# A change to a kernel

A Trainium2 kernel in Tile for eight cores. Each change is traced through the code before it is run; then its result is given, and at the end why.

## The inputs

From the reference program:

~~~python
kernel_name = 'mk_adj_resnorm_d2_adj_256_fabafa'
def setup_float32(seed: int = 0):
    np.random.seed(seed)
    _w = jnp.asarray
    def _rec_inputs():
        import jax
        import jax.numpy as jnp
        _gk = jax.random.key(0)
        x = -0.0002928 + 1 * jax.random.normal(jax.random.fold_in(_gk, 1), (16, 1024, 256), jnp.float32)
        _a = jax.random.bernoulli(jax.random.fold_in(_gk, 2), 0.03125, (1024, 1024))
        _a = jnp.logical_or(_a, jnp.swapaxes(_a, -1, -2))
        _a = jnp.logical_or(_a, jnp.eye(1024, dtype=bool))
        _af = _a.astype(jnp.float32)
        _af = _af * jax.random.uniform(jax.random.fold_in(_gk, 3), (1024, 1024), jnp.float32, 0.05, 5.06092)
        adj = _af
        return x, adj
    x, adj = _rec_inputs()
    def _L0_gnn_setup():
        import jax, jax.numpy as jnp
        import numpy as np
        HEADS = 4
        key = jax.random.key(0)
        k1, k2, k3 = jax.random.split(key, 3)
        B, N, C = (16, 1024, 256)
        x = jax.random.normal(k1, (B, N, C), dtype=jnp.float32)
        para = jnp.ones((1, C, 32, 32), dtype=jnp.float32)
        adj = jax.random.normal(k2, (N, N), dtype=jnp.float32)
        kv_w = jax.random.normal(k3, (C, 2 * C), dtype=jnp.float32) * 0.02
        return {'x': x, 'para': para, 'adj': adj, 'kv_w': kv_w}
    _L0_gnn_all = _L0_gnn_setup()
    _L0_gnn_in = {k: v for k, v in _L0_gnn_all.items() if k in ('para', 'kv_w', )}
    del _L0_gnn_all
    def _L1_gnn_setup():
        import jax, jax.numpy as jnp
        import numpy as np
        EPS = 1e-05
        def _batchnorm(x, gamma, beta):
            mu = jnp.mean(x, axis=0)
            var = jnp.var(x, axis=0)
            return (x - mu) * jax.lax.rsqrt(var + EPS) * gamma + beta
        key = jax.random.key(0)
        ks = jax.random.split(key, 4)
        b, n, d, h, o = (32, 2048, 256, 512, 256)
        features = jax.random.normal(ks[0], (b, n, d), dtype=jnp.float32)
        A = jax.random.uniform(ks[1], (n, n), dtype=jnp.float32)
        lim1 = float(np.sqrt(6.0 / (d + h)))
        W1 = jax.random.uniform(ks[2], (h, d), minval=-lim1, maxval=lim1, dtype=jnp.float32)
        b1 = jnp.zeros((h,), jnp.float32)
        lim2 = float(np.sqrt(6.0 / (h + o)))
        W2 = jax.random.uniform(ks[3], (o, h), minval=-lim2, maxval=lim2, dtype=jnp.float32)
        b2 = jnp.zeros((o,), jnp.float32)
        g1 = jnp.ones((h,), jnp.float32)
        be1 = jnp.zeros((h,), jnp.float32)
        g2 = jnp.ones((o,), jnp.float32)
        be2 = jnp.zeros((o,), jnp.float32)
        return {'features': features, 'A': A, 'W1': W1, 'b1': b1, 'g1': g1, 'be1': be1, 'W2': W2, 'b2': b2, 'g2': g2, 'be2': be2}
    _L1_gnn_all = _L1_gnn_setup()
    _L1_gnn_in = {k: v for k, v in _L1_gnn_all.items() if k in ('W1', 'b1', 'g1', 'be1', 'W2', 'b2', 'g2', 'be2', )}
    del _L1_gnn_all
    return {
        "x": x,
        "adj": adj,
        "L0_gnn_para": _L0_gnn_in["para"],
        "L0_gnn_kv_w": _L0_gnn_in["kv_w"],
        "L1_gnn_W1": _L1_gnn_in["W1"],
        "L1_gnn_b1": _L1_gnn_in["b1"],
        "L1_gnn_g1": _L1_gnn_in["g1"],
        "L1_gnn_be1": _L1_gnn_in["be1"],
        "L1_gnn_W2": _L1_gnn_in["W2"],
        "L1_gnn_b2": _L1_gnn_in["b2"],
        "L1_gnn_g2": _L1_gnn_in["g2"],
        "L1_gnn_be2": _L1_gnn_in["be2"],
    }
def setup_inputs():
    return {k: jnp.asarray(v).astype(jnp.bfloat16) for k, v in setup_float32(0).items()}
~~~

## The kernel

This version passes the check below. Parts that the changes do not touch are left out, as marked.

~~~python
# ... lines 1 to 5 stand in the diff
    PhysicalAddress,
    get_dma_mask_from_physical,
    logical_to_physical_core_id,
)
from concourse.masks import make_identity
NODE = TRN2_NUM_CORES_PER_NODE
BF = mybir.dt.bfloat16
F32 = mybir.dt.float32
ACT = mybir.ActivationFunctionType
ALU = mybir.AluOpType
AX = mybir.AxisListType
B = 2
N = 1024
C = 256
T = 8
H = 4
# ... lines 22 to 28 stand in the diff
    return {"x": (("core_a", "core_b", "hbm"), None, None)}
def kernel(tc, ins, outs):
# ... lines 31 to 41 stand in the diff
        nc.vector.memset(eps_t[:], EPS)
        x1 = keep.tile([128, B, T, C], BF, name="x1")
        W1T = keep.tile([128, 2, HID], BF, name="W1T")
        W2T = keep.tile([128, 4, C], BF, name="W2T")
        g1 = keep.tile([128, 4], BF, name="g1")
        be1 = keep.tile([128, 4], BF, name="be1")
        g2 = keep.tile([128, 2], BF, name="g2")
# ... lines 49 to 55 stand in the diff
            AT = ep.tile([128, T, N], BF, name="AT")
            para = ep.tile([128, 2, N], BF, name="para")
            kvw = ep.tile([128, 2, 2 * C], BF, name="kvw")
            kT = ep.tile([128, B, 2, N], BF, name="kT")
# ... lines 60 to 70 stand in the diff
            av = adj_d.rearrange("(t p) m -> p t m", p=128)
# ... lines 72 to 81 stand in the diff
                )
            nc.sync.dma_start_transpose(out=W1T[:], in_=ins["L1_gnn_W1"][:, :])
            nc.sync.dma_start_transpose(out=W2T[:], in_=ins["L1_gnn_W2"][:, :])
            nc.sync.dma_start(out=g1[:], in_=ins["L1_gnn_g1"].rearrange("(k p) -> p k", p=128))
            nc.sync.dma_start(out=be1[:], in_=ins["L1_gnn_be1"].rearrange("(k p) -> p k", p=128))
            nc.sync.dma_start(out=g2[:], in_=ins["L1_gnn_g2"].rearrange("(k p) -> p k", p=128))
# ... lines 88 to 343 stand in the diff
            nc.vector.memset(trip[:], float(B * N))
            for i in range(nt):
                nc.vector.bn_aggr(mv[:, i, :], st[:, i, :, :])
            nc.vector.tensor_copy(trip[:, :, 1], mv[:, :, 0])
            nc.vector.tensor_scalar(out=trip[:, :, 2], in0=mv[:, :, 1], scalar1=float(B * N), scalar2=None, op0=ALU.mult)
            slots = keep.tile([128, 8, nt, 3], F32, name=f"slots{name}")
            with tc.collective(replica_groups=[list(range(8))], shared_outs=[slots[:]], sems=1) as cc:
                inc = cc.remote_dma_broadcast_einops(
                    slots[:].rearrange("p r n k -> p r (n k)"), trip[:].rearrange("p n k -> p (n k)"),
                    remote_sem=cc.sems[0], repeat="R p f -> S p R f",
                )
                cc.wait_inc(cc.sems[0], inc, acquire=[slots[:]])
            gm = keep.tile([128, nt, 2], F32, name=f"gm{name}")
            for i in range(nt):
                nc.vector.bn_aggr(gm[:, i, :], slots[:, :, i, :])
            return gm
        def scale_shift(gm, g, be, nt, name):
            sd = keep.tile([128, nt], F32, name=f"sd{name}")
            nc.scalar.activation(out=sd[:], in_=gm[:, :, 1], func=ACT.Sqrt, bias=eps_t[:, 0:1])
            nc.vector.reciprocal(sd[:], sd[:])
            s = keep.tile([128, nt], F32, name=f"s{name}")
            t = keep.tile([128, nt], F32, name=f"t{name}")
            nc.vector.tensor_tensor(out=s[:], in0=sd[:], in1=g[:], op=ALU.mult)
            nc.vector.tensor_tensor(out=t[:], in0=gm[:, :, 0], in1=s[:], op=ALU.mult)
            nc.vector.tensor_tensor(out=t[:], in0=be[:], in1=t[:], op=ALU.subtract)
            return s, t
        gm1 = exchange(st1[:], 4, 2 * B, "a")
        s1, t1 = scale_shift(gm1, g1, be1, 4, "a")
        with tc.sbuf_pool(name="late", bufs=1) as lp, tc.sbuf_pool(name="lw", bufs=3) as lw:
            parts = [lp.tile([128, 8, PT_, C], BF, name=f"part{i}") for i in range(PIECES)]
            hr = lp.tile([128, 4, B, N], BF, name="hr")
            oraw = lp.tile([128, 2, B * N], BF, name="oraw")
            yT = lp.tile([128, 2, B * N], BF, name="yT")
            fin = [lp.tile([128, PT_, C], BF, name=f"fin{i}") for i in range(PIECES)]
            st2 = lp.tile([128, 2, 4, 6], F32, name="st2")
            hv = hraw[:].rearrange("p h b n -> p h (b n)")
            hrv = hr[:].rearrange("p h b n -> p h (b n)")
            for ch in range(4):
                sl = slice(ch * 512, (ch + 1) * 512)
                for ht in range(4):
                    if ht < 2:
                        nc.scalar.activation(
                            out=hrv[:, ht, sl], in_=hv[:, ht, sl], func=ACT.Relu, scale=s1[:, ht : ht + 1],
                            bias=t1[:, ht : ht + 1],
                        )
                    else:
                        tmp = lw.tile([128, 512], BF, name="tmp")
                        nc.vector.tensor_scalar(
                            out=tmp[:], in0=hv[:, ht, sl], scalar1=s1[:, ht : ht + 1], scalar2=t1[:, ht : ht + 1],
                            op0=ALU.mult, op1=ALU.add,
                        )
                        nc.vector.tensor_scalar(out=hrv[:, ht, sl], in0=tmp[:], scalar1=0.0, scalar2=None, op0=ALU.max)
                for ot in range(2):
                    ps = misc()
                    for k in range(4):
                        nc.tensor.matmul(
                            ps[:], lhsT=W2T[:, k, ot * 128 : (ot + 1) * 128], rhs=hrv[:, k, sl],
                            start=(k == 0), stop=(k == 3),
                        )
                    nc.vector.bn_stats(st2[:, ot, ch, :], ps[:])
                    nc.scalar.copy(out=oraw[:, ot, sl], in_=ps[:])
            gm2 = exchange(st2[:], 2, 4, "b")
            s2, t2 = scale_shift(gm2, g2, be2, 2, "b")
            x1v = x1[:].rearrange("p b t c -> p (b t) c")
            with tc.collective(
                replica_groups=[list(range(8))], shared_outs=[p[:] for p in parts], sems=PIECES
            ) as cc:
                for pc in range(PIECES):
                    sl = slice(pc * 512, (pc + 1) * 512)
                    for ot in range(2):
                        nc.vector.tensor_scalar(
                            out=yT[:, ot, sl], in0=oraw[:, ot, sl], scalar1=s2[:, ot : ot + 1],
                            scalar2=t2[:, ot : ot + 1], op0=ALU.mult, op1=ALU.add,
                        )
                    ps2 = [misc((128, 2, C)) for _ in range(2)]
                    s6 = lw.tile([128, PT_, 6], F32, name="s6l")
                    mv = lw.tile([128, PT_, 2], F32, name="mvl")
                    for i in range(PT_):
                        tt = pc * PT_ + i
                        p = ps2[i // 2][:, i % 2, :]
                        nc.tensor.matmul(p, lhsT=ident[:], rhs=x1v[:, tt, :], start=(i % 2 == 0), stop=False)
                        for ot in range(2):
                            nc.tensor.matmul(
                                ps2[i // 2][:, i % 2, ot * 128 : (ot + 1) * 128],
                                lhsT=yT[:, ot, tt * 128 : (tt + 1) * 128], rhs=ident[:], start=False,
                                stop=(i % 2 == 1 and ot == 1),
                            )
                    for i in range(PT_):
                        nc.vector.bn_stats(s6[:, i, :], ps2[i // 2][:, i % 2, :])
                        nc.vector.bn_aggr(mv[:, i, :], s6[:, i, :])
                    sd = lw.tile([128, PT_], F32, name="sdl")
                    nm = lw.tile([128, PT_], F32, name="nml")
                    nc.scalar.activation(out=sd[:], in_=mv[:, :, 1], func=ACT.Sqrt, bias=eps_t[:, 0:1])
                    nc.vector.reciprocal(sd[:], sd[:])
                    nc.vector.scalar_tensor_tensor(
                        out=nm[:], in0=mv[:, :, 0], scalar=-1.0, in1=sd[:], op0=ALU.mult, op1=ALU.mult
                    )
                    for i in range(PT_):
                        p = ps2[i // 2][:, i % 2, :]
                        nc.scalar.activation(
                            out=fin[pc][:, i, :], in_=p, func=ACT.Identity, scale=sd[:, i : i + 1], bias=nm[:, i : i + 1]
                        )
                for arm in tc.SwitchCoreId([mybir.EngineType.Pool], n=2 * NODE):
# ... lines 447 to 453 left out
                    dst = logical_to_physical_core_id(lg - rank, arm.node_id_4, trn_type="TRN2")
                    mask = get_dma_mask_from_physical(arm.pa.phys, dst)
                    pa = PhysicalAddress.from_phys(dst)
                    for i in range(PIECES):
                        cc.remote_dma_fused(
                            [
                                remote_transfer(
                                    dst_ids=[DstId(rid=pa.rid, pnc=pa.pnc)], dma_engine_mask=mask,
                                    remote_sem=cc.sems[i].sem, src=fin[i][:], dst=parts[i][:, rank, :, :],
# ... lines 463 to 467 left out
            with tc.If(pid == 0):
                k = 0
                for i in range(PIECES):
                    for r in range(8):
                        src = fin[i][:] if r == 0 else parts[i][:, r, :, :]
                        eng = nc.sync if k % 2 == 0 else nc.scalar
                        k += 1
                        eng.dma_start(out=ov[:, r, i * PT_ : (i + 1) * PT_, :], in_=src)
def recv_total(arm):
    lg0 = arm.logical % NODE - arm.logical % 8
    dst = logical_to_physical_core_id(lg0, arm.node_id_4, trn_type="TRN2")
    total = 0
    for r in range(1, 8):
        src = logical_to_physical_core_id(lg0 + r, arm.node_id_4, trn_type="TRN2")
        total += bin(get_dma_mask_from_physical(src, dst)).count("1")
    return total
~~~

## The check

Each version is built for the chip and then run in the instruction-level simulator with its race detector on. The run must end, and the outputs must be finite and agree with the reference within bounds. A version can fail by a data race, a semaphore race, a deadlock, NaN or inf, wrong values, a read of memory that it has not written, or a refusal by the build. The simulator fills memory that was never written with NaN and refuses most reads of bytes that still belong to an earlier tile. Tile gives a tile its slot at its first write; tiles of one tag take their slots in the order in which the code first writes them, while other ready work may be reordered; a deadlock over slots is found when the kernel is built.

## Change 1, to the kernel above

~~~diff
--- before.py
+++ after.py
@@ -1,5 +1,5 @@
 import numpy as np
-from concourse import bass, mybir
+from concourse import dve_ops, mybir
 from concourse.kernels.custom_comms.operand import DstId, remote_transfer
 from concourse.libnrt import (
     TRN2_NUM_CORES_PER_NODE,
@@ -22,7 +22,8 @@
 HD = 64
 HID = 512
 EPS = 1e-5
-SM_SCALE = 2.0 * (1.0 + 1e-6) / (np.sqrt(HD) + 1e-6)
+FMAX = 3.4028234e38
+SM_SCALE = 1.0 * (1.0 + 1e-6) / (np.sqrt(HD) + 1e-6)
 PIECES = 4
 PT_ = B * T // PIECES
 def input_shard_spec():
@@ -31,11 +32,16 @@
     nc = tc.nc
     out = outs[0]
     x_d, adj_d = ins["x"], ins["adj"]
+    ET = mybir.EngineType
     with tc.sbuf_pool(name="keep", bufs=1) as keep, tc.psum_pool(name="psx", bufs=2) as psx, tc.psum_pool(
         name="pso", bufs=1
     ) as pso, tc.psum_pool(name="psm", bufs=2) as psm:
         def misc(shape=(128, 512), dt=F32):
             return psm.tile(list(shape), dt, name="misc")
+        def xtile():
+            return psx.tile([128, 2, 512], F32, name="X")
+        def otile():
+            return pso.tile([128, 2, 4, 128], F32, name="O")
         ident = keep.tile([128, 128], BF, name="ident")
         make_identity(nc, ident[:])
         eps_t = keep.tile([128, 1], F32, name="eps_t")
@@ -49,7 +55,7 @@
         be2 = keep.tile([128, 2], BF, name="be2")
         hraw = keep.tile([128, 4, B, N], BF, name="hraw")
         st1 = keep.tile([128, 4, 2 * B, 6], F32, name="st1")
-        with tc.sbuf_pool(name="early", bufs=1) as ep, tc.sbuf_pool(name="work", bufs=3) as wp:
+        with tc.sbuf_pool(name="early", bufs=1) as ep, tc.sbuf_pool(name="work", bufs=2) as wp:
             xs = ep.tile([128, B, T, C], BF, name="xs")
             xT = ep.tile([128, B, 2, N], BF, name="xT")
             adj = ep.tile([128, T, N], BF, name="adj")
@@ -60,11 +66,10 @@
             qT = ep.tile([128, B, 2, N], BF, name="qT")
             va = ep.tile([128, B, T, H, HD + 1], BF, name="va")
             att = ep.tile([128, B, T, C], BF, name="att")
-            yy = ep.tile([128, B, T, C], BF, name="yy")
             fs = ep.tile([128, B, T, C], BF, name="fs")
             aggT = ep.tile([128, B, 2, N], BF, name="aggT")
             drow = ep.tile([128, N], F32, name="drow")
-            rec = ep.tile([128, B, H, T], F32, name="rec")
+            rec = ep.tile([128, B, 2, 2, 2, 4], F32, name="rec")
             nc.sync.dma_start_transpose(out=xT[:, 0, :, :], in_=x_d[0, :, :])
             nc.scalar.dma_start(out=kvw[:], in_=ins["L0_gnn_kv_w"].rearrange("(k p) o -> p k o", p=128))
             nc.scalar.dma_start(out=xs[:, 0, :, :], in_=x_d[0, :, :].rearrange("(t p) c -> p t c", p=128))
@@ -72,10 +77,10 @@
             for i in range(4):
                 nc.sync.dma_start(out=adj[:, 2 * i : 2 * i + 2, :], in_=av[:, 2 * i : 2 * i + 2, :])
             nc.sync.dma_start_transpose(out=xT[:, 1, :, :], in_=x_d[1, :, :])
-            nc.scalar.dma_start(out=xs[:, 1, :, :], in_=x_d[1, :, :].rearrange("(t p) c -> p t c", p=128))
-            nc.scalar.dma_start(
+            nc.sync.dma_start(
                 out=para[:], in_=ins["L0_gnn_para"].rearrange("a (k p) h w -> p (a k) (h w)", p=128)
             )
+            nc.sync.dma_start(out=xs[:, 1, :, :], in_=x_d[1, :, :].rearrange("(t p) c -> p t c", p=128))
             for i in range(4):
                 nc.sync.dma_start_transpose(
                     out=AT[:, :, i * 256 : (i + 1) * 256], in_=adj_d[i * 256 : (i + 1) * 256, :]
@@ -88,256 +93,340 @@
             nc.sync.dma_start(out=be2[:], in_=ins["L1_gnn_be2"].rearrange("(k p) -> p k", p=128))
             invc = ep.tile([128, 128], BF, name="invc")
             nc.vector.memset(invc[:], 1.0 / C)
+            invh = ep.tile([128, 128], BF, name="invh")
+            nc.vector.memset(invh[:], 0.5 / C)
             onec = ep.tile([128, 1], BF, name="onec")
             nc.vector.memset(onec[:], 1.0)
+            warm = fs[:, 0, 0:2, :].rearrange("p t c -> p (t c)")
+            nc.gpsimd.memset(warm, 0.0)
+            mhalf = ep.tile([128, T], F32, name="mhalf")
+            nc.vector.memset(mhalf[:], -0.5)
+            ones_f = ep.tile([128, 128], F32, name="ones_f")
+            nc.gpsimd.memset(ones_f[:], 1.0)
             nc.gpsimd.memset(va[:, :, :, :, HD : HD + 1], 1.0)
             cn = ep.tile([128, B, T], F32, name="cn")
             ncn = ep.tile([128, B, T], F32, name="ncn")
-            crow, chalf, W = {}, {}, {}
-            def channel_mean(b):
-                crow[b] = wp.tile([128, N], F32, name="crow", bufs=1)
-                chalf[b] = wp.tile([128, N], F32, name="chalf", bufs=1)
-                for hf in range(2):
-                    ps = misc()
+            crow, W = {}, {}
+            def mm(out_ap, lhsT, rhs, start, stop):
+                nc.tensor.matmul(out_ap, lhsT=lhsT, rhs=rhs, start=start, stop=stop)
+            def rowmean(ps, b, w):
+                for hf in range(2):
                     for k in range(2):
-                        nc.tensor.matmul(
-                            ps[:], lhsT=invc[:], rhs=xT[:, b, k, hf * 512 : (hf + 1) * 512],
-                            start=(k == 0), stop=(k == 1),
-                        )
-                    sl = slice(hf * 512, (hf + 1) * 512)
-                    nc.scalar.copy(out=crow[b][:, sl], in_=ps[:])
-                    nc.vector.tensor_scalar(out=chalf[b][:, sl], in0=ps[:], scalar1=0.5, scalar2=None, op0=ALU.mult)
+                        mm(ps[:, hf, :], w[:], xT[:, b, k, hf * 512 : (hf + 1) * 512], k == 0, k == 1)
+            def colmean(b, neg):
                 pc = misc()
                 for t in range(T):
                     for k in range(2):
-                        nc.tensor.matmul(
-                            pc[:, t : t + 1], lhsT=xT[:, b, k, t * 128 : (t + 1) * 128], rhs=invc[:, 0:1],
-                            start=(t == 0 and k == 0), stop=(t == T - 1 and k == 1),
+                        mm(
+                            pc[:, t : t + 1], xT[:, b, k, t * 128 : (t + 1) * 128], invc[:, 0:1],
+                            t == 0 and k == 0, t == T - 1 and k == 1,
                         )
                 nc.vector.tensor_copy(cn[:, b, :], pc[:, 0:T])
-                nc.vector.tensor_scalar(out=ncn[:, b, :], in0=pc[:, 0:T], scalar1=-1.0, scalar2=None, op0=ALU.mult)
-            def w_tile(b, t, abs_on_act, mult_on_pool):
+                nc.vector.tensor_scalar(out=ncn[:, b, :], in0=pc[:, 0:T], scalar1=neg, scalar2=None, op0=ALU.mult)
+            def q_evac(b, ct, hf, ps_ap):
+                sl = slice(hf * 512, (hf + 1) * 512)
+                nc.vector.custom_op(
+                    dve_ops.TENSOR_MUL_SAT, out=qT[:, b, ct, sl], in0=ps_ap, in1=para[:, ct, sl], s0=FMAX, s1=0.0
+                )
+            def kT_mm(ps_ap, b, hp, hf):
+                for k in range(2):
+                    mm(ps_ap, kvw[:, k, hp * 128 : (hp + 1) * 128], xT[:, b, k, hf * 512 : (hf + 1) * 512], k == 0, k == 1)
+            def v_piece(b, t2):
+                ps = misc((128, 2, C))
+                for i in range(2):
+                    for k in range(2):
+                        mm(
+                            ps[:, i, :], xT[:, b, k, (2 * t2 + i) * 128 : (2 * t2 + i + 1) * 128],
+                            kvw[:, k, C : 2 * C], i == 0 and k == 0, i == 1 and k == 1,
+                        )
+                nc.vector.tensor_copy(
+                    va[:, b, 2 * t2 : 2 * t2 + 2, :, 0:HD], ps[:].rearrange("p t (h d) -> p t h d", h=H)
+                )
+            def kT_piece(b, hp, hf):
+                ps = misc()
+                kT_mm(ps[:], b, hp, hf)
+                nc.vector.tensor_copy(kT[:, b, hp, hf * 512 : (hf + 1) * 512], ps[:])
+            def w0_tile(t, abs_on_act):
                 sg = wp.tile([128, N], BF, name="sg")
-                u = wp.tile([128, N], F32, name="u", bufs=2)
-                W[b, t] = wp.tile([128, N], BF, name="W", bufs=12)
+                u = wp.tile([128, N], F32, name="u")
+                W[0, t] = wp.tile([128, N], BF, name="W", bufs=9)
                 if abs_on_act:
-                    nc.scalar.activation(out=u[:], in_=crow[b][:], func=ACT.Abs, bias=ncn[:, b, t : t + 1])
+                    nc.scalar.activation(out=u[:], in_=crow[0][:], func=ACT.Abs, bias=ncn[:, 0, t : t + 1])
                     nc.scalar.activation(out=sg[:], in_=u[:], func=ACT.Sigmoid, scale=-1.0)
                 else:
                     nc.vector.scalar_tensor_tensor(
-                        out=u[:], in0=crow[b][:], scalar=cn[:, b, t : t + 1], in1=chalf[b][:],
+                        out=u[:], in0=crow[0][:], scalar=cn[:, 0, t : t + 1],
+                        in1=chalf0[:].rearrange("p h n -> p (h n)"), op0=ALU.min, op1=ALU.subtract,
+                    )
+                    nc.scalar.activation(out=sg[:], in_=u[:], func=ACT.Sigmoid, scale=2.0, bias=ncn[:, 0, t : t + 1])
+                nc.vector.tensor_tensor(out=W[0, t][:], in0=sg[:], in1=adj[:, t, :], op=ALU.mult)
+            U1 = {}
+            def u1_tile(t, on_pool):
+                if on_pool:
+                    u = wp.tile([128, N], F32, name="up")
+                    nc.gpsimd.tensor_scalar(
+                        out=u[:], in0=crow[1][:], scalar1=cn[:, 1, t : t + 1], scalar2=2.0, op0=ALU.min, op1=ALU.mult
+                    )
+                    nc.gpsimd.tensor_tensor(out=u[:], in0=u[:], in1=crow[1][:], op=ALU.subtract)
+                    U1[t] = (u, 0.5)
+                else:
+                    u = wp.tile([128, N], F32, name="u")
+                    nc.vector.scalar_tensor_tensor(
+                        out=u[:], in0=crow[1][:], scalar=cn[:, 1, t : t + 1], in1=chalf1[:],
                         op0=ALU.min, op1=ALU.subtract,
                     )
-                    nc.scalar.activation(out=sg[:], in_=u[:], func=ACT.Sigmoid, scale=2.0, bias=ncn[:, b, t : t + 1])
-                eng = nc.gpsimd if mult_on_pool else nc.vector
-                eng.tensor_tensor(out=W[b, t][:], in0=sg[:], in1=adj[:, t, :], op=ALU.mult)
-            def kv(b):
-                for hp in range(2):
-                    for hf in range(2):
-                        ps = misc()
-                        for k in range(2):
-                            nc.tensor.matmul(
-                                ps[:], lhsT=kvw[:, k, hp * 128 : (hp + 1) * 128],
-                                rhs=xT[:, b, k, hf * 512 : (hf + 1) * 512], start=(k == 0), stop=(k == 1),
-                            )
-                        nc.any.tensor_copy(kT[:, b, hp, hf * 512 : (hf + 1) * 512], ps[:])
-                for t2 in range(4):
-                    ps = misc((128, 2, C))
-                    for i in range(2):
-                        for k in range(2):
-                            nc.tensor.matmul(
-                                ps[:, i, :], lhsT=xT[:, b, k, (2 * t2 + i) * 128 : (2 * t2 + i + 1) * 128],
-                                rhs=kvw[:, k, C : 2 * C], start=(i == 0 and k == 0), stop=(i == 1 and k == 1),
-                            )
-                    nc.any.tensor_copy(
-                        va[:, b, 2 * t2 : 2 * t2 + 2, :, 0:HD],
-                        ps[:].rearrange("p t (h d) -> p t h d", h=H),
-                    )
-            def q_evac(b, ct, hf, ps_ap):
-                sl = slice(hf * 512, (hf + 1) * 512)
-                qr = wp.tile([128, 512], BF, name="qr")
-                nc.vector.tensor_tensor(out=qr[:], in0=ps_ap, in1=para[:, ct, sl], op=ALU.mult)
-                nc.vector.tensor_scalar(out=qT[:, b, ct, sl], in0=qr[:], scalar1=0.0, scalar2=None, op0=ALU.max)
-            channel_mean(0)
-            for t in range(T):
-                w_tile(0, t, abs_on_act=(t % 2 == 0), mult_on_pool=(t in (2, 5)))
-            gx = [psx.tile([128, 2, 512], F32, name="X") for _ in range(2)]
-            for t in range(T):
-                for ct in range(2):
-                    for hf in range(2):
-                        nc.tensor.matmul(
-                            gx[ct][:, hf, :], lhsT=xs[:, 0, t, ct * 128 : (ct + 1) * 128],
-                            rhs=W[0, t][:, hf * 512 : (hf + 1) * 512], start=(t == 0), stop=(t == T - 1),
-                        )
-            kv(0)
-            for ct in range(2):
-                for hf in range(2):
-                    q_evac(0, ct, hf, gx[ct][:, hf, :])
-            channel_mean(1)
-            for t in range(T):
-                w_tile(1, t, abs_on_act=False, mult_on_pool=(t % 2 == 1))
+                    U1[t] = (u, 1.0)
+            def w1_tile(t):
+                u, sc = U1[t]
+                th = wp.tile([128, N], F32, name="th")
+                nc.scalar.activation(out=th[:], in_=u[:], func=ACT.Tanh, scale=sc, bias=ncn[:, 1, t : t + 1])
+                W[1, t] = wp.tile([128, N], BF, name="W", bufs=9)
+                nc.vector.scalar_tensor_tensor(
+                    out=W[1, t][:], in0=th[:], scalar=1.0, in1=adj[:, t, :], op0=ALU.add, op1=ALU.mult
+                )
             deg = ep.tile([128, T], F32, name="deg")
             dinv = ep.tile([128, T], F32, name="dinv")
             dg = ep.tile([128, T], F32, name="dg")
-            mhalf = ep.tile([128, T], F32, name="mhalf")
-            nc.vector.memset(mhalf[:], -0.5)
-            ones_f = ep.tile([128, 128], F32, name="ones_f")
-            nc.vector.memset(ones_f[:], 1.0)
-            def degrees():
-                pd = misc()
-                for t in range(T):
-                    for k in range(T):
-                        nc.tensor.matmul(
-                            pd[:, t : t + 1], lhsT=adj[:, k, t * 128 : (t + 1) * 128], rhs=onec[:],
-                            start=(t == 0 and k == 0), stop=False,
-                        )
-                    for k in range(T):
-                        nc.tensor.matmul(
-                            pd[:, t : t + 1], lhsT=AT[:, k, t * 128 : (t + 1) * 128], rhs=onec[:],
-                            start=False, stop=(t == T - 1 and k == T - 1),
-                        )
+            rsum = ep.tile([128, T], F32, name="rsum")
+            def rowsums():
                 for t in range(T):
                     junk = wp.tile([128, 128], BF, name="junk")
                     nc.vector.scalar_tensor_tensor(
                         out=junk[:], in0=adj[:, t, t * 128 : (t + 1) * 128], scalar=1.0, in1=ident[:],
                         op0=ALU.mult, op1=ALU.mult, accum_out=dg[:, t : t + 1],
                     )
-                nc.vector.scalar_tensor_tensor(
-                    out=deg[:], in0=pd[:, 0:T], scalar=1.0, in1=dg[:], op0=ALU.add, op1=ALU.subtract
-                )
-                nc.gpsimd.tensor_tensor(out=dinv[:], in0=deg[:], in1=mhalf[:], op=ALU.pow)
                 for t in range(T):
                     blk = AT[:, t, t * 128 : (t + 1) * 128]
                     nc.gpsimd.tensor_tensor(out=blk, in0=blk, in1=ident[:], op=ALU.add)
+            def degrees():
+                pd = misc()
+                for t in range(T):
+                    for k in range(T):
+                        mm(pd[:, t : t + 1], adj[:, k, t * 128 : (t + 1) * 128], onec[:], t == 0 and k == 0, False)
+                    for k in range(T):
+                        mm(pd[:, t : t + 1], AT[:, k, t * 128 : (t + 1) * 128], onec[:], False, t == T - 1 and k == T - 1)
+                    yield 400
+                nc.vector.tensor_tensor(out=deg[:], in0=pd[:, 0:T], in1=dg[:], op=ALU.subtract)
+                nc.gpsimd.tensor_tensor(out=dinv[:], in0=deg[:], in1=mhalf[:], op=ALU.pow)
+            def drows():
                 for hf in range(2):
                     pr = misc()
                     for i in range(4):
                         t = hf * 4 + i
                         dd = wp.tile([128, 128], F32, name="dd")
-                        nc.gpsimd.tensor_scalar(out=dd[:], in0=ident[:], scalar1=dinv[:, t : t + 1], scalar2=None, op0=ALU.mult)
-                        nc.tensor.matmul(
-                            pr[:, i * 128 : (i + 1) * 128], lhsT=ones_f[:], rhs=dd[:], start=(i == 0), stop=(i == 3)
-                        )
+                        nc.gpsimd.tensor_scalar(
+                            out=dd[:], in0=ident[:], scalar1=dinv[:, t : t + 1], scalar2=None, op0=ALU.mult
+                        )
+                        mm(pr[:, i * 128 : (i + 1) * 128], ones_f[:], dd[:], i == 0, i == 3)
+                        yield 250
                     nc.vector.tensor_copy(drow[:, hf * 512 : (hf + 1) * 512], pr[:])
             def g1_piece(ct, hf):
                 ps = misc()
                 for t in range(T):
-                    nc.tensor.matmul(
-                        ps[:], lhsT=xs[:, 1, t, ct * 128 : (ct + 1) * 128],
-                        rhs=W[1, t][:, hf * 512 : (hf + 1) * 512], start=(t == 0), stop=(t == T - 1),
-                    )
+                    mm(ps[:], xs[:, 1, t, ct * 128 : (ct + 1) * 128], W[1, t][:, hf * 512 : (hf + 1) * 512], t == 0, t == T - 1)
+                    if t % 2 == 1:
+                        yield 432
                 q_evac(1, ct, hf, ps[:])
+            def agg_mm(ps_ap, b, dt, nh, m0, m1):
+                for mt in range(m0, m1):
+                    mm(
+                        ps_ap, fs[:, b, mt, dt * 128 : (dt + 1) * 128], AT[:, mt, nh * 512 : (nh + 1) * 512],
+                        mt == 0, mt == T - 1,
+                    )
+            def agg_evac(b, dt, nh, ps_ap):
+                sl = slice(nh * 512, (nh + 1) * 512)
+                nc.vector.tensor_tensor(out=aggT[:, b, dt, sl], in0=ps_ap, in1=drow[:, sl], op=ALU.mult)
             def agg_piece(b, dt, nh):
                 ps = misc()
-                for mt in range(T):
-                    nc.tensor.matmul(
-                        ps[:], lhsT=fs[:, b, mt, dt * 128 : (dt + 1) * 128],
-                        rhs=AT[:, mt, nh * 512 : (nh + 1) * 512], start=(mt == 0), stop=(mt == T - 1),
-                    )
-                sl = slice(nh * 512, (nh + 1) * 512)
-                nc.vector.tensor_tensor(out=aggT[:, b, dt, sl], in0=ps[:], in1=drow[:, sl], op=ALU.mult)
+                for m in range(0, T, 2):
+                    agg_mm(ps[:], b, dt, nh, m, m + 2)
+                    yield 432
+                agg_evac(b, dt, nh, ps[:])
+            def h_mm(ps_ap, b, ht, nh):
+                for k in range(2):
+                    mm(ps_ap, W1T[:, k, ht * 128 : (ht + 1) * 128], aggT[:, b, k, nh * 512 : (nh + 1) * 512], k == 0, k == 1)
             def h_piece(b, ht, nh):
                 ps = misc()
-                for k in range(2):
-                    nc.tensor.matmul(
-                        ps[:], lhsT=W1T[:, k, ht * 128 : (ht + 1) * 128],
-                        rhs=aggT[:, b, k, nh * 512 : (nh + 1) * 512], start=(k == 0), stop=(k == 1),
-                    )
+                h_mm(ps[:], b, ht, nh)
                 nc.vector.bn_stats(st1[:, ht, b * 2 + nh, :], ps[:])
-                if b == 0:
-                    nc.vector.tensor_copy(hraw[:, ht, b, nh * 512 : (nh + 1) * 512], ps[:])
-                else:
-                    nc.scalar.copy(out=hraw[:, ht, b, nh * 512 : (nh + 1) * 512], in_=ps[:])
+                nc.vector.tensor_copy(hraw[:, ht, b, nh * 512 : (nh + 1) * 512], ps[:])
+                yield 432
             def ln1(b, nh, last):
                 ts4 = slice(nh * 4, nh * 4 + 4)
                 eng = nc.vector if last else nc.gpsimd
-                eng.tensor_tensor(out=yy[:, b, ts4, :], in0=att[:, b, ts4, :], in1=xs[:, b, ts4, :], op=ALU.add)
+                eng.tensor_tensor(out=att[:, b, ts4, :], in0=att[:, b, ts4, :], in1=xs[:, b, ts4, :], op=ALU.add)
                 s6 = wp.tile([128, 4, 6], F32, name="s6")
                 mv = wp.tile([128, 4, 2], F32, name="mv")
                 for i in range(4):
-                    nc.vector.bn_stats(s6[:, i, :], yy[:, b, nh * 4 + i, :])
+                    nc.vector.bn_stats(s6[:, i, :], att[:, b, nh * 4 + i, :])
                 for i in range(4):
                     nc.vector.bn_aggr(mv[:, i, :], s6[:, i, :])
                 rs = wp.tile([128, 4], F32, name="rs")
-                nm = wp.tile([128, 4], F32, name="nm")
-                ve = wp.tile([128, 4], F32, name="ve")
-                nc.vector.tensor_scalar(out=ve[:], in0=mv[:, :, 1], scalar1=EPS, scalar2=None, op0=ALU.add)
-                nc.gpsimd.tensor_tensor(out=rs[:], in0=ve[:], in1=mhalf[:, 0:4], op=ALU.pow)
+                if last:
+                    nc.scalar.activation(out=rs[:], in_=mv[:, :, 1], func=ACT.Sqrt, bias=eps_t[:, 0:1])
+                    nc.vector.reciprocal(rs[:], rs[:])
+                else:
+                    ve = wp.tile([128, 4], F32, name="ve")
+                    nc.vector.tensor_scalar(out=ve[:], in0=mv[:, :, 1], scalar1=EPS, scalar2=None, op0=ALU.add)
+                    nc.gpsimd.tensor_tensor(out=rs[:], in0=ve[:], in1=mhalf[:, 0:4], op=ALU.pow)
                 rd = wp.tile([128, 4], F32, name="rd")
                 nc.vector.tensor_tensor(out=rd[:], in0=rs[:], in1=dinv[:, ts4], op=ALU.mult)
-                for i in range(4):
-                    t = nh * 4 + i
-                    nc.vector.tensor_scalar(
-                        out=fs[:, b, t, :], in0=yy[:, b, t, :], scalar1=mv[:, i, 0:1], scalar2=rd[:, i : i + 1],
-                        op0=ALU.subtract, op1=ALU.mult,
-                    )
-                for i in range(4):
-                    t = nh * 4 + i
-                    nc.vector.tensor_scalar(
-                        out=x1[:, b, t, :], in0=yy[:, b, t, :], scalar1=mv[:, i, 0:1], scalar2=rs[:, i : i + 1],
-                        op0=ALU.subtract, op1=ALU.mult,
-                    )
-            back = []
-            def pull(k=1):
-                for _ in range(k):
-                    if back:
-                        back.pop(0)()
-            def attention_group(b, nh, hp, every):
-                o = [pso.tile([128, 4, 128], F32, name=f"O{j}") for j in range(2)]
-                for mt in range(T):
-                    X = psx.tile([128, 2, 512], F32, name="X")
-                    for j in range(2):
-                        pj = slice(j * 64, (j + 1) * 64)
-                        nc.tensor.matmul(
-                            X[:, j, :], lhsT=kT[pj, b, hp, mt * 128 : (mt + 1) * 128],
-                            rhs=qT[pj, b, hp, nh * 512 : (nh + 1) * 512], start=True, stop=True,
-                        )
-                    P = wp.tile([128, 2, 512], BF, name="P", bufs=5)
-                    nc.scalar.activation(out=P[:], in_=X[:], func=ACT.Exp, scale=SM_SCALE)
-                    for j in range(2):
-                        for nt in range(4):
-                            nc.tensor.matmul(
-                                o[j][:, nt, 0 : HD + 1], lhsT=P[:, j, nt * 128 : (nt + 1) * 128],
-                                rhs=va[:, b, mt, 2 * hp + j, :], start=(mt == 0 and nt == 0),
-                                stop=(mt == T - 1 and nt == 3),
+                for dst, sc, e in ((fs, rd, nc.vector), (x1, rs, nc.vector if last else nc.gpsimd)):
+                    for i in range(4):
+                        t = nh * 4 + i
+                        e.tensor_scalar(
+                            out=dst[:, b, t, :], in0=att[:, b, t, :], scalar1=mv[:, i, 0:1], scalar2=sc[:, i : i + 1],
+                            op0=ALU.subtract, op1=ALU.mult,
+                        )
+            units = [(b, nh, hp, mt) for b in range(B) for nh in range(2) for hp in range(2) for mt in range(T)]
+            NU = len(units)
+            Xs, Ps, Os = {}, {}, {}
+            def S(u):
+                b, nh, hp, mt = units[u]
+                Xs[u] = xtile()
+                for j in range(2):
+                    pj = slice(j * 64, (j + 1) * 64)
+                    mm(
+                        Xs[u][:, j, :], kT[pj, b, hp, mt * 128 : (mt + 1) * 128],
+                        qT[pj, b, hp, nh * 512 : (nh + 1) * 512], True, True,
+                    )
+            def EXP(u):
+                Ps[u] = wp.tile([128, 2, 512], BF, name="P", bufs=5)
+                nc.scalar.activation(
+                    out=Ps[u][:], in_=Xs.pop(u)[:], func=ACT.Exp, scale=SM_SCALE * (2.0 if units[u][0] == 0 else 1.0)
+                )
+            def PV(u):
+                b, nh, hp, mt = units[u]
+                if mt == 0:
+                    Os[0] = otile()
+                o, P = Os[0], Ps.pop(u)
+                for j in range(2):
+                    for nt in range(4):
+                        mm(
+                            o[:, j, nt, 0 : HD + 1], P[:, j, nt * 128 : (nt + 1) * 128], va[:, b, mt, 2 * hp + j, :],
+                            mt == 0 and nt == 0, mt == T - 1 and nt == 3,
+                        )
+                if mt == T - 1:
+                    r = rec[:, b, nh, hp, :, :]
+                    nc.vector.reciprocal(r, o[:, :, :, HD])
+                    nc.vector.tensor_tensor(
+                        out=att[:, b, nh * 4 : nh * 4 + 4, hp * 128 : (hp + 1) * 128].rearrange(
+                            "p t (j d) -> p j t d", j=2
+                        ),
+                        in0=o[:, :, :, 0:HD], in1=r.unsqueeze(3).broadcast_to([128, 2, 4, HD]), op=ALU.mult,
+                    )
+                    if hp == 1:
+                        ln1(b, nh, last=(b == 1 and nh == 1))
+            def once(f, *a):
+                def g():
+                    cost = f(*a)
+                    yield cost or 450
+                return g()
+            with tc.manual_schedule(engines={ET.PE, ET.Activation}):
+                wps = misc()
+                for i in range(8):
+                    mm(wps[:], warm[:, 0:128], warm, i == 0, i == 7)
+                colmean(0, -1.0)
+                c0 = xtile()
+                rowmean(c0, 0, invc)
+                crow[0] = wp.tile([128, N], F32, name="crow")
+                nc.scalar.copy(out=crow[0][:, 0:512], in_=c0[:, 0, :])
+                nc.vector.tensor_copy(crow[0][:, 512:1024], c0[:, 1, :])
+                chalf0 = xtile()
+                rowmean(chalf0, 0, invh)
+                for t in range(T):
+                    w0_tile(t, abs_on_act=t in (0, 3, 6))
+                ko = [xtile() for _ in range(1)]
+                for hf in range(2):
+                    kT_mm(ko[0][:, hf, :], 0, 0, hf)
+                nc.vector.tensor_copy(kT[:, 0, 0, :], ko[0][:].rearrange("p h n -> p (h n)"))
+                gm_ = [misc() for _ in range(2)]
+                go = otile()
+                acc = {(0, 0): gm_[0][:], (0, 1): gm_[1][:]}
+                for hf in range(2):
+                    acc[1, hf] = go[:, hf, :, :].rearrange("p a b -> p (a b)")
+                for t in range(T):
+                    for ct in range(2):
+                        for hf in range(2):
+                            mm(
+                                acc[ct, hf], xs[:, 0, t, ct * 128 : (ct + 1) * 128],
+                                W[0, t][:, hf * 512 : (hf + 1) * 512], t == 0, t == T - 1,
                             )
-                    if (mt % every) == every - 1:
-                        pull()
-                for j in range(2):
-                    h = 2 * hp + j
-                    r = rec[:, b, h, nh * 4 : nh * 4 + 4]
-                    nc.vector.reciprocal(r, o[j][:, :, HD])
-                    nc.vector.tensor_tensor(
-                        out=att[:, b, nh * 4 : nh * 4 + 4, h * HD : (h + 1) * HD], in0=o[j][:, :, 0:HD],
-                        in1=r.unsqueeze(2).broadcast_to([128, 4, HD]), op=ALU.mult,
-                    )
-            back.append(lambda: kv(1))
-            back.append(degrees)
-            for ct in range(2):
-                for hf in range(2):
-                    back.append(lambda ct=ct, hf=hf: g1_piece(ct, hf))
-            for nh in range(2):
-                for hp in range(2):
-                    attention_group(0, nh, hp, 2)
-                ln1(0, nh, last=False)
-            while back:
-                pull()
-            for nh in range(2):
-                for dt in range(2):
-                    back.append(lambda dt=dt, nh=nh: agg_piece(0, dt, nh))
-                for ht in range(4):
-                    back.append(lambda ht=ht, nh=nh: h_piece(0, ht, nh))
-            for nh in range(2):
-                for hp in range(2):
-                    attention_group(1, nh, hp, 2)
-                ln1(1, nh, last=True)
-            while back:
-                pull()
-            for nh in range(2):
-                for dt in range(2):
-                    agg_piece(1, dt, nh)
-                for ht in range(4):
-                    h_piece(1, ht, nh)
+                    if t == 3:
+                        k1_ = xtile()
+                        for hf in range(2):
+                            kT_mm(k1_[:, hf, :], 0, 1, hf)
+                        nc.vector.tensor_copy(kT[:, 0, 1, :], k1_[:].rearrange("p h n -> p (h n)"))
+                    if t == 6:
+                        c1 = xtile()
+                        rowmean(c1, 1, invc)
+                        crow[1] = wp.tile([128, N], F32, name="crow")
+                        nc.scalar.copy(out=crow[1][:], in_=c1[:].rearrange("p h n -> p (h n)"))
+                q_evac(0, 0, 0, acc[0, 0])
+                q_evac(0, 0, 1, acc[0, 1])
+                q_evac(0, 1, 0, acc[1, 0])
+                q_evac(0, 1, 1, acc[1, 1])
+                S(0)
+                S(1)
+                colmean(1, -0.5)
+                chalf1 = wp.tile([128, N], F32, name="chalf", bufs=1)
+                nc.gpsimd.tensor_scalar(out=chalf1[:], in0=crow[1][:], scalar1=0.5, scalar2=None, op0=ALU.mult)
+                rowsums()
+                bg = []
+                for t2 in range(4):
+                    bg.append((0, 2 * t2, once(v_piece, 0, t2)))
+                bg.append((4, 13, degrees()))
+                for hf in range(2):
+                    bg.append((0, 29, once(kT_piece, 1, 0, hf)))
+                for t2 in range(4):
+                    bg.append((0, 29, once(v_piece, 1, t2)))
+                for hf in range(2):
+                    bg.append((10, 29, once(kT_piece, 1, 1, hf)))
+                bg.append((16, 29, drows()))
+                for hf in range(2):
+                    bg.append((22, 29, g1_piece(0, hf)))
+                for hf in range(2):
+                    bg.append((22, 37, g1_piece(1, hf)))
+                for nh in range(2):
+                    for dt in range(2):
+                        bg.append((39, NU, agg_piece(0, dt, nh)))
+                    for ht in range(4):
+                        bg.append((39, NU, h_piece(0, ht, nh)))
+                budget = 0.0
+                for u in range(NU + 1):
+                    if u < NU:
+                        EXP(u)
+                    if u + 2 < NU:
+                        S(u + 2)
+                    if u <= 14 and u % 2 == 0:
+                        u1_tile(u // 2, on_pool=(u // 2) in (1, 3, 6))
+                    if 4 <= u <= 18 and u % 2 == 0:
+                        w1_tile((u - 4) // 2)
+                    budget = min(budget + 430, 900)
+                    while bg and (bg[0][1] <= u or (budget > 0 and bg[0][0] <= u)):
+                        try:
+                            budget -= next(bg[0][2])
+                        except StopIteration:
+                            bg.pop(0)
+                    if u >= 1:
+                        PV(u - 1)
+                while bg:
+                    for _ in bg[0][2]:
+                        pass
+                    bg.pop(0)
+                for nh in range(2):
+                    ag = xtile()
+                    for dt in range(2):
+                        agg_mm(ag[:, dt, :], 1, dt, nh, 0, T)
+                        agg_evac(1, dt, nh, ag[:, dt, :])
+                for nh in range(2):
+                    for h2 in range(2):
+                        hp_ = xtile()
+                        for i in range(2):
+                            ht = 2 * h2 + i
+                            h_mm(hp_[:, i, :], 1, ht, nh)
+                            nc.vector.bn_stats(st1[:, ht, 2 + nh, :], hp_[:, i, :])
+                            nc.scalar.copy(out=hraw[:, ht, 1, nh * 512 : (nh + 1) * 512], in_=hp_[:, i, :])
         def exchange(st, nt, chunks, name):
             trip = keep.tile([128, nt, 3], F32, name=f"trip{name}")
             mv = keep.tile([128, nt, 2], F32, name=f"mv{name}")
~~~

### Trace

1. The hunks in order.
 - Imports: `bass` out, `dve_ops` in.
 - Constants: `FMAX` added; `SM_SCALE` loses its factor 2.0.
 - PSUM helpers: `xtile` (tag X, psx), `otile` (tag O, pso, replaces O0/O1).
 - Pools: work goes from bufs 3 to 2, `yy` is gone, `rec` is reshaped.
 - DMA: `para` and `xs[:,1]` move to the sync queue.
 - Body: `invh`, `warm`, `mhalf`, `ones_f`; new W paths; q by `custom_op`; `rowsums` apart from `degrees`; attention as 64 units under `manual_schedule` for PE and Activation, with generators in `bg`; `ln1` in place in `att`.

2. PSUM space. X is 2×512×4 = 4096 bytes, two banks, two slots: 4 banks. O is 2×4×128×4 = 4096 bytes, one slot: 2 banks. `misc` is 2 banks. The total is 8 of 8.

3. SBUF space, padded to 32 bytes per partition.
 - keep: 256+32+8192+2048+2048+128+16384+384 = 29472; the exchange and scale tiles add 608+384, giving 30464.
 - early: seven of 8192 = 57344; adj and AT 32768; para 4096; kvw 2048; va 8320; drow 4096; rec 256; invc and invh 512; ones_f 512; cn and ncn 128; onec, mhalf, deg, dinv, dg, rsum 192. Sum 110272.
 - work: crow 8192, chalf 4096, sg 4096, u, up and th 24576, W 9×2048 = 18432, P 10240, junk 512, dd 1024, small tiles 448. Sum 71616.
 - Total 212352. The Trainium skill puts usable SBUF at about 208 KiB; taken as about 212,800 bytes, about 450 remain. The old version sums to 30464+118176+63488 = 212128. Growth is 224 bytes; it fits, narrowly.

4. Opening block, PE order: `wps` (misc), `pc` (misc), `c0` (X), `chalf0` (X), `ko` (X), `gm_` (two misc), `go` (O).
 - `ko` needs c0's slot, freed by the ACT and DVE copies into `crow[0]`.
 - Does `k1_` at t == 3 stick? It may need chalf0's slot, last read by u of t=7 on DVE. That u needs the u slot of t=5, freed by its Sigmoid. All these Sigmoids precede anything on ACT that waits for the accumulators. No cycle.
 - `c1` at t == 6 waits for a kT copy, of `ko` or `k1_`, or for chalf0's last read. `crow[1]` has its own second slot.
 - S(0) and S(1) follow, in slots freed by the `k1_` copy and the `c1` copy. Open.

5. Main loop slots. S(u+2) takes the X slot of S(u), freed by EXP(u), which is written first in that trip. P has five slots: EXP(5) needs PV(0), written at u=1. PV(8) rewrites O after the DVE evacuation of unit 7's group; PV(0) does so after `q_evac` of `acc[1,*]`. Background pieces run one at a time, so at most one misc is held open across a yield. No wait points forward.

6. u, up, th and W slots.
 - u of t=4 (u=8) needs t=0's, read by tanh at u=4. t=5 (u=10) needs t=2's, read at u=8. t=7 (u=14) needs t=4's, read at u=12.
 - up of t=6 (u=12) needs t=1's, read at u=6.
 - W[1,0] is the ninth tile and free; W[1,1] reuses W[0,0], last read in the accumulator loop. This closes.

7. Producers before readers in the background queue.
 - u=0: the head has deadline 0; `next` runs `v_piece(0,0)`, budget 430−450 = −20, a second `next` pops it. PV(0) is written at u=1.
 - `v_piece(0,t2)` is forced by u = 2·t2; PV(2·t2) is written one trip later.
 - `degrees` is forced by u=13; `ln1(0,0)` follows PV(15) at u=16 and reads `dinv`.
 - kT, va and qT ct 0 of b=1 are forced by u=29; S(32) is written at u=30. qT ct 1 is forced by 37; S(40) is written at 38.
 - `g1_piece` starts no earlier than 22; W[1,7] is written at u=18.
 - `agg_piece(0,..)` starts at 39; `ln1(0,1)` is at u=32, `drows` by 29. At u=64 everything left is forced, and the b=1 tail comes after PV(63) and `ln1(1,1)`. No read precedes its write.

8. Weights. For b=0, 2·(min − 0.5·c) − cn = −|d| enters Sigmoid, or Abs with scale −1. For b=1, `ncn` holds −0.5·cn, so tanh sees −|d|/2; the pool form is 2·min − crow with scale 0.5, the same. Then 1 + tanh(−|d|/2) = 2·sigmoid(−|d|), so q is doubled for b=1. The EXP scale is doubled only when `units[u][0] == 0`. Both equal the old product.

9. Degrees. Did `deg` lose its 1? The old form added 1.0 and put the identity into AT afterwards. Now `rowsums()` is written before the `degrees()` generator is advanced, so the AT matmuls already sum the +1. The formula `pd - dg` agrees, up to bf16 rounding of one diagonal element against a sum of hundreds. The identity is added once only, so aggregation is unchanged.

10. Accumulation bits. Bank j of O gets `start` only at mt == 0 and nt == 0; by the skill's PSUM page the other three column groups find clear bits and overwrite. `go[:, hf]` and X halves are each one whole bank. `pd` starts once, at t=0, k=0.

11. Engine legality.
 - Pool reads crow, cn, att, xs, ident: all SBUF.
 - The `chalf0` operand is the only PSUM tensor of its instruction; in `q_evac` para is SBUF.
 - The O evacuation has three free dims (2,4,64) in each operand; `r` of `rec[:, b, nh, hp]` is [128,2,4], broadcast on d. The skill describes tensor_tensor as three 3-D patterns, so it fits if partitions are separate, as the 4-D operand layout with its channel count suggests.
 - `TENSOR_MUL_SAT` with s0 = FMAX and s1 = 0: its definition is left out; as a clamp it is mul then relu. FMAX rounds to the largest fp32, hence finite.
 - `rsum` is never written or read; no access arises.

12. Aliases and in-place work. `warm` views fs[:,0,0:2], 512 columns, zeroed by Pool before the PE reads; `ln1(0,0)` overwrites it later, ordered by Tile's tracking of the same tile. `att` is added in place, then only read by the stats, fs and x1. The final `ln1` uses Sqrt and reciprocal with `eps_t`, which is initialised. In the tail, bn_stats and the ACT copy read one X bank; Tile serializes two engines on a bank. The crow[0] copies use different banks.

13. `bass` is used in no printed line; lines 447 to 453 and 463 to 467 are left out and cannot be judged.

14. No fault was followed to a failure. The riskiest new access is S(32) reading qT and kT of b=1, closed by the deadline 29 in `bg.append((22, 29, g1_piece(0, hf)))` and its neighbours. Residual risk lies in the about 450 bytes of SBUF margin and the unseen custom op. The forecast is that it passes.

Verdict before the run: it passes the check (chance of passing: 78 in 100).

### Result

The version passed the check.

## Why change 1 passed

A near version read memory that it had not written, or went out of bounds:

~~~text
concourse.bass_interp.WorkerFailure: Worker process crashed during simulation: 1 (exit code 1), 2 (exit code 1), 3 (exit code 1), 4 (exit code 1), 5 (exit code 1), 6 (exit code 1), 7 (exit code 1), 8 (exit code 1)
Worker 1 raised RuntimeError: Attempt to read data for sbuf tensor dinv_177 (id: 39) accessed memory that's uninitialized
(The other workers' errors are in this exception's `raised`, and on stderr.)
~~~

From that version to this one:

~~~diff
--- before.py
+++ after.py
@@ -376,9 +376,9 @@
                 for t2 in range(4):
                     bg.append((0, 2 * t2, once(v_piece, 0, t2)))
+                bg.append((4, 13, degrees()))
                 for hf in range(2):
                     bg.append((0, 29, once(kT_piece, 1, 0, hf)))
                 for t2 in range(4):
                     bg.append((0, 29, once(v_piece, 1, t2)))
-                bg.append((10, 29, degrees()))
                 for hf in range(2):
                     bg.append((10, 29, once(kT_piece, 1, 1, hf)))
~~~

The order in which the code writes `dinv` and reads it is decided by the background queue, not by data flow. `ln1(0,0)` is called inside `PV(15)`, at u = 16, and its `rd` multiply reads `dinv[:, ts4]`; only the tail of `degrees()` writes `dinv`. `bg.append((4, 13, degrees()))` stands directly behind the four `v_piece(0, t2)` entries. By hand the budget starts the generator at u = 4, spends its eight yields of 400 by u = 10 and reaches the `pow` at u = 11; the deadline 13 would force it anyway.

In the near version the entry was `(10, 29, degrees())` behind six more pieces of 450. There it starts at u = 10, has its eighth yield at u = 16 and writes `dinv` at u = 17, one trip after the read. Deadline 29 forces nothing before that. A read written ahead of its only write has no producer to depend on, which fits the message that `dinv_177` "accessed memory that's uninitialized"; the message names the tensor but not the reader, and by the code `ln1(0,0)` is the only reader written before u = 17: `drows()` stands behind `degrees()` in the queue, and `ln1(0,1)` comes at u = 32.

The rule is from the code: a generator's instructions exist only once `next` reaches them.

On a chip. No chip run of this version is shown, and a pass in the simulator leaves that open.

The trace in hindsight. The forecast was right. Step 7 decided it: it set `degrees` "forced by u=13" against `ln1(0,0)` "at u=16", exactly the pair the near version broke. The last step named `S(32)` and the `g1_piece` deadline as the riskiest access instead. That one holds too: the passing run executes it, but no near version that breaks it is shown. The SBUF sums recount to 212352 bytes with about 450 left. Steps 3 and 11 left the thin margin and the unprinted definition of `TENSOR_MUL_SAT` as doubts; the pass settles both for the check. Step 11 rested on a guess about that operation, and step 13 left unprinted lines unjudged.

To carry over. When instructions are emitted by generators from a queue with start trips and deadlines, compute the trip at which each producer's last line is emitted and compare it with the trip of the first read, counting the queue entries ahead of it.
